# A change to a kernel

A Trainium2 kernel in raw Bass. Each change is traced through the code before it is run; then its result is given, and at the end why.

## The inputs

From the reference program:

~~~python
kernel_name = 'mk_gnn_preln_d2_gnn_r8_32d1f5'
~~~

The reference program's inputs, by name, type and shape:

~~~text
x: float32 [12500, 128]
src: int32 [200000]
dst: int32 [200000]
edge_type_4: int32 [200000]
edge_weight: float32 [200000]
L0_gnn_W1: float32 [4, 128, 128]
L0_gnn_root1: float32 [128, 128]
L0_gnn_b1: float32 [128]
L0_gnn_W2: float32 [4, 128, 128]
L0_gnn_root2: float32 [128, 128]
L0_gnn_b2: float32 [128]
L1_gnn_W: float32 [128, 128]
L1_gnn_b: float32 [128]
~~~

## The kernel

This version passes the check below. Parts that the changes do not touch are left out, as marked.

~~~python
import concourse.bass as bass
from concourse import mybir
from contextlib import ExitStack
P = 128
CG = 4
UG = 4
UC = CG * UG
RING = 4
NSLOT = RING * UC
W = 48
# ... lines 11 to 19 stand in the diff
RANGE_EPS = 1e-8
def build(nc, x, src, dst, etype, weight, W1, root1, b1, W2, root2, b2, W3, b3, out):
    fp32, bf16, i32 = mybir.dt.float32, mybir.dt.bfloat16, mybir.dt.int32
    ALU, ACT, AX = mybir.AluOpType, mybir.ActivationFunctionType, mybir.AxisListType.X
    REDUCE_MAX = bass.bass_isa.ReduceOp.max
    N, D = x.shape
    E = src.shape[0]
    R = W1.shape[0]
    RD = R * D
    NT = -(-N // P)
    last_rows = N - (NT - 1) * P
    ACC = max(NT * P, N + W)
    C = -(-E // P)
    tail_edges = E - (C - 1) * P
    NG = -(-C // CG)
    NU = -(-NG // UG)
    NI = -(-NU // RING)
    NO = NU // SE
    AO = NU // AE
    last_units = NU - (NI - 1) * RING
    last_chunks = C - (NU - 1) * UC
    CT = -(-C // P)
    MB = -(-CT // 4)
# ... lines 43 to 51 stand in the diff
    assert NT % BT == 0 and RING == XR
    assert D == P and RD == 512 and NU == NT and NT % 2 == 0 and last_units == 2 and NI > 4
    assert NG <= 512 and MB >= 4 and CT > 1 and NSLOT <= P and NG == (NU - 1) * UG + 3 and NT % 4 == 2
    table0 = nc.dram_tensor("table0", (N, D), fp32, kind="Internal").ap()
    table1 = nc.dram_tensor("table1", (NT * P, RD), fp32, kind="Internal").ap()
    table2 = nc.dram_tensor("table2", (NT * P, 2 * D), fp32, kind="Internal").ap()
    row_bytes = 4 * D
    in_bytes = [t.rearrange("n d -> (n d)").unsqueeze(0).bitcast(mybir.dt.uint8) for t in (table0, table1, table2)]
    gathered = (table0, table1.rearrange("n (r d) -> (n r) d", d=D), table2.rearrange("n (a d) -> (n a) d", d=D))
    ctx = ExitStack()
    with ctx:
        def sb(name, shape, dt=fp32):
            return ctx.enter_context(nc.sbuf_tensor(name, shape, dt))
# ... lines 65 to 72 stand in the diff
        base_i = sb("base_i", [1, NG], i32)
        first_node = sb("first_node", [P, NU * UG])
        idx = sb("idx", [P, NSLOT], i32)
        rows = sb("rows", [P, NSLOT, D])
        spare = sb("spare", [P, 2, D])
        single_src, single_type = sb("single_src", [NO, P], i32), sb("single_type", [NO, P], i32)
# ... lines 79 to 91 stand in the diff
        tile_T = sb("tile_T", [P, 2, P])
        st = sb("st", [P, 2, RD])
        gagg = st[:, 0, :]
# ... lines 95 to 101 stand in the diff
        zeros = sb("zeros", [P, P])
        row0 = sb("row0", [P, P])
        iota = sb("iota", [P, RD])
# ... lines 105 to 112 left out
        flag = sb("flag", [1, 1], i32)
        gtmp = sb("gtmp", [P, 6])
        bank = [ctx.enter_context(nc.psum_tensor(f"bank{k}", [P, 512], fp32)) for k in range(8)]
        list_ps, first_ps, base_ps, w3_ps, ext_ps, extg_ps = bank[4:8], bank[3], bank[0], bank[5], bank[6], bank[7]
        half_ps, mix_ps, wide_ps, own0_ps, turn_ps = bank[0:4], bank[4], bank[5], bank[6], bank[7]
        own_ps = turn_ps[:, P:2 * P]
        agg_ps, fin_ps, end_ps = bank[0:4], bank[4:6], bank[7]
# ... lines 120 to 126 stand in the diff
        s_cast_a, s_cast_d = sem("s_cast_a"), sem("s_cast_d")
        s_turned = sem("s_turned")
        s_copied_d, s_copied_a = sem("s_copied_d"), sem("s_copied_a")
        s_base, s_base_c = sem("s_base"), sem("s_base_c")
        s_ext, s_ext_t, s_ext_b, s_extg = sem("s_ext"), sem("s_ext_t"), sem("s_ext_b"), sem("s_extg")
        s_flag = sem("s_flag")
        s_w3, s_w3c = sem("s_w3"), sem("s_w3c")
        s_clear = sem("s_clear")
        s_step = sem("s_step")
        s_hold = sem("s_hold")
        s_idx, s_eq, s_window = sem("s_idx"), sem("s_eq"), sem("s_window")
        s_row = [[sem(f"s_row{g}_{k}") for k in range(CG - 1)] for g in range(RING * UG)]
        s_tail = [sem(f"s_tail{k}") for k in range(last_chunks)]
        s_agg, s_acc = sem("s_agg"), sem("s_acc")
        s_begun = sem("s_begun")
        s_single = [[sem(f"s_single{r}{b}") for b in range(2)] for r in range(3)]
        s_single_at = sem("s_single_at")
        s_single_list = sem("s_single_list")
        s_by_act = [sem(f"s_by_act{b}") for b in range(2)]
        s_idx_part, s_agg_part = sem("s_idx_part"), sem("s_agg_part")
        s_stats, s_mv, s_std, s_rstd, s_shift, s_norm, s_tab = (
            sem(n) for n in ("s_stats", "s_mv", "s_std", "s_rstd", "s_shift", "s_norm", "s_tab"))
        s_wide, s_half, s_sums, s_mix = (sem(n) for n in ("s_wide", "s_half", "s_sums", "s_mix"))
        s_hturn, s_hT, s_own0, s_own0_add = (sem(n) for n in ("s_hturn", "s_hT", "s_own0", "s_own0_add"))
        s_prep, s_fin, s_fin_a, s_fin_d = (sem(n) for n in ("s_prep", "s_fin", "s_fin_a", "s_fin_d"))
        s_own, s_own_sb, s_zero = sem("s_own"), sem("s_own_sb"), sem("s_zero")
        s_load = [sem(f"s_load{k}") for k in range(2)]
        s_hload = [sem(f"s_hload{k}") for k in range(2)]
        s_x, s_tabled = [sem(f"s_x{b}") for b in range(NB)], [sem("s_tabled_a"), sem("s_tabled_b")]
        s_stored = [sem("s_stored0"), sem("s_stored1")]
# ... lines 157 to 162 stand in the diff
            eng.wait_ge(s, v)
        def hold(eng, at=None):
            if not isinstance(at, int):
                eng.sem_inc(s_hold)
        def first(b, n):
            return isinstance(b, int) and b < n
# ... lines 169 to 181 left out
        def chunks_of(u):
            return UC if not isinstance(u, int) else min(UC, C - u * UC)
        def group_chunks(u, q):
            return CG if not isinstance(u, int) else min(CG, C - (u * UG + q) * CG)
        def columns(t, n=1):
# ... lines 187 to 229 stand in the diff
        def pairs_of(s):
            return len(range(s, NT // 2, 2))
        def stored_by(r, s, n):
            return 16 * ((0, NT // 2, NT // 2 + pairs_of(s))[r] + n)
# ... lines 234 to 239 left out
        def inner_of(t, s):
            return hT[:, 0, :] if isinstance(t, int) and t == NT - 1 else tile_T[:, s, :]
        def wide_row_of(t, s):
            if isinstance(t, int) and t == NT - 1:
                return sums[:, 0, :, :].rearrange("p g w -> p (g w)")[:, 0:RD]
            return st[:, s, :]
        def agg_of(u, v, q):
# ... lines 247 to 252 stand in the diff
            if b < NB - 1:
                return [(0, BT, P)]
            return [(0, BT - 1, P), (BT - 1, BT, last_rows)]
        ZB = EARLY
        TURNS = (1, 2, 0, 3)
        TABLED = [16 * sum(len(block_parts(b)) for b in bs) for bs in (range(ZB), range(ZB, NB))]
# ... lines 259 to 262 left out
        def _(eng):
            first_edges = src[0:P * P].rearrange("(p e) -> p e", e=P)
            eng.dma_start(first_f.bitcast(i32), first_edges).then_inc(s_first, 16)
# ... lines 266 to 272 left out
            for a, arr in ((1, src), (2, dst), (0, etype), (3, weight)):
                to = lists[a] if arr is weight else lists[a].bitcast(i32)
# ... lines 275 to 288 left out
            def load_pair(to, fr, t, signal):
# ... lines 290 to 293 left out
                else:
                    for k in range(2):
                        n = tile_rows(t + k)
                        eng.dma_start(to[0:n, s + k, :], fr[(t + k) * P:(t + k) * P + n, :]).then_inc(signal[s // 2], 16)
# ... lines 298 to 306 left out
            for to, fr in weights:
                eng.dma_start(to, fr).then_inc(s_weights, 16)
            last = NO * SE * UC * P
            for to, arr in ((single_src, src), (single_type, etype)):
# ... lines 311 to 317 stand in the diff
                for lo, hi, n in block_parts(b):
                    eng.dma_start(table0[(b * BT + lo) * P:(b * BT + hi - 1) * P + n, :].rearrange("(t p) d -> p t d", p=n),
                                  block(b)[0:n, lo:hi, :]).then_inc(s_tabled[b >= ZB], 16)
            for k in range(2):
                eng.wait_ge(s_tabled[k], TABLED[k])
            for t in range(0, XR, 2):
                load_pair(h_rows, table0, t, s_hload)
            def table1_out(t):
                eng.wait_ge(s_fin_a, t + 1)
                eng.dma_start(table1[t * P:(t + 1) * P, :], wide_row_of(t, t % 2)).then_inc(s_stored[t % 2], 16)
# ... lines 328 to 348 left out
            def table_stored(r):
                for s in range(2):
                    eng.wait_ge(s_stored[s], stored_by(r, s, 0))
            def out_pair(t):
                s = t // 2 % 2
                if t < NT - 2:
                    eng.wait_ge(s_fin_d, t + (NT + 2))
                    eng.dma_start(out[t * P:(t + 2) * P, :].rearrange("(a p) d -> p a d", p=P),
                                  st[:, s, 0:2 * D].rearrange("p (a d) -> p a d", a=2)).then_inc(s_stored[s], 16)
                else:
                    for k in range(2):
                        n = tile_rows(t + k)
                        eng.wait_ge(s_fin_d, t + k + (NT + 1))
                        eng.dma_start(out[(t + k) * P:(t + k) * P + n, :], st[0:n, s, k * D:(k + 1) * D]).then_inc(s_stored[s], 16)
                if t + XR < NT:
                    load_x2(t + XR)
            def single_rows(r, j, lo, hi):
                n = single_number(r, j)
                if lo == 0:
# ... lines 368 to 374 stand in the diff
                        else:
                            eng.wait_ge(s_agg, (r0 - 1) * NU + u + 1)
                numbers, table = single_at[r], in_bytes[r]
                to = single_buffer(n).bitcast(mybir.dt.uint8)
                for p in range(lo, hi, OB):
                    found = nc.values_load_multi_w_load_instructions(
                        numbers[j:j + 1, p:p + OB], engines=(mybir.EngineType.SP,), min_val=0,
                        max_val=table.shape[1] - row_bytes,
                        skip_runtime_bounds_check_because="the lists name nodes of the graph alone")[1]
                    for k in range(OB):
                        eng.dma_start(to[p + k:p + k + 1, :], table[0:1, bass.ds(found[k], row_bytes)]
                                      ).then_inc(s_single[r][n % 2], 16)
            def singles(r, u):
                if u < 2:
# ... lines 389 to 397 stand in the diff
                if u > 2:
                    table1_out(u - 3)
                    if u % 2 == 0 and u < NT:
# ... lines 401 to 421 left out
        def _(eng):
# ... lines 423 to 430 left out
            def gather(table, slot, signal):
                eng.indirect_dma_start(
                    out=rows[:, slot, :], out_offset=None, in_=table[:, :],
                    in_offset=bass.IndirectOffsetOnAxis(ap=idx[:, slot:slot + 1], axis=0)).then_inc(signal, 16)
            def gather_unit(table, r, i, v):
# ... lines 436 to 441 left out
                for k in range(chunks_of(u)):
                    if halves and k == HC:
# ... lines 444 to 450 stand in the diff
            eng.wait_ge(s_flag, 1)
            narrow = eng.value_load(flag[0:1, 0:1], min_val=0, max_val=1)
            def table_ready(r):
                if r == 0:
                    for k in range(2):
                        eng.wait_ge(s_tabled[k], TABLED[k])
                else:
                    for s in ((1, 0) if r == 1 else (0, 1)):
                        eng.wait_ge(s_stored[s], stored_by(r, s, 0))
# ... lines 460 to 462 left out
            def general(r):
                table_ready(r)
                with eng.Fori(0, C) as c:
                    eng.wait_ge(s_gidx, c + (r * C + 1))
# ... lines 467 to 479 left out
        def _(eng):
# ... lines 481 to 486 left out
            def table_rows(b, last):
# ... lines 488 to 490 left out
                for lo, hi, n in block_parts(b):
                    for t in range(lo, hi):
                        a = block(b)[0:n, t, :]
                        ins = normalise(a, a, b % 2, t)
# ... lines 495 to 501 left out
            part = lists[0][0:C - full, full:full + P]
# ... lines 503 to 542 left out
            def finish0(t, s, n):
# ... lines 544 to 548 left out
                if t < NT - 1:
                    wait(eng, s_stored[s], n * 16)
                eng.activation(wide_row_of(t, s), wide_of(t)[:, :], ACT.Copy).then_inc(s_fin_a, 1)
            def finish1(t, v, n, events):
# ... lines 553 to 555 left out
                if not isinstance(t, int):
                    eng.wait_ge(s_stored[v // 2], n * 16 + stored_by(1, 0, 0))
                normalise(st[:, v // 2, s * 2 * D:s * 2 * D + D], fin_of(t, s)[:, 0:D], s, 0).then_inc(s_fin_a, 1)
            def finish1_last(events):
                t = NT - 2
                h = t // 2 % 2
                root_of_var(t + events, 0, 2)
# ... lines 563 to 568 stand in the diff
                    eng.activation(sums[:, v % 2, 2 * h:2 * h + w, :].rearrange("p g w -> p (g w)"),
                                   half_ps[v % 2 * 2 + h][:, 0:w * RW], ACT.Copy).then_inc(s_sums, 1)
                def unit(i, v):
                    u = i * RING + v
                    for q in range(UG):
                        n = group_chunks(u, q) if first(u, RING) else 0
# ... lines 575 to 583 left out
                        if n:
                            eng.wait_ge(s_shift, NB + g + 1)
                            for k in range(n):
                                slot = rows[:, v * UC + q * CG + k, :]
                                ins = normalise(slot, slot, p, k)
                            ins.then_inc(s_norm, 1)
                        if q == UG - 1 and u == 0:
# ... lines 591 to 596 stand in the diff
                units(unit)
                sums_out(NU - 1, NU - 1, 0, 2)
                sums_out(NU - 1, NU - 1, 1, NG - (NU - 1) * UG - 2)
                eng.wait_ge(s_acc, NG)
                eng.wait_ge(s_own0_add, NT)
                prep(0, NT - 2, (NT - 2) % 2)
                prep(0, NT - 1, (NT - 1) % 2)
                for t in range(NT - 3, NT):
# ... lines 605 to 645 stand in the diff
                    with eng.Fori(0, C) as c:
                        with eng.Fori(0, NT) as v:
                            event = c * NT + v + 1
                            eng.wait_ge(s_gagg, event)
                            eng.activation(gagg, agg_ps[0][:, :], ACT.Copy).then_inc(s_gagg_sb, 1)
                eng.wait_ge(s_gacc, (r + 1) * C * NT)
# ... lines 652 to 666 left out
            with eng.Else():
                for r in range(3):
                    general(r)
# ... lines 670 to 676 stand in the diff
                return (s_copied_a, t + 1 + (MB if a == 3 else 0)) if a in (0, 3) else (s_copied_d, (a - 1) * MB + t + 1)
            cast = ((s_cast_a, 1), (s_cast_d, 1), (s_cast_d, 2), (s_list[3], 16 * LIST_LOADS))
            for n in range(4 * MB):
                a, t4 = TURNS[n // MB], n % MB
                if n == 3 * MB:
                    eng.wait_ge(s_const_d, N_CONST_D)
                    eng.wait_ge(s_copied_d, 2 * MB)
                    eng.matmul(base_ps[:, 0:NG], row0[:, :], key_col[:, 0:C:CG], start=True, stop=True).then_inc(s_base, 1)
# ... lines 685 to 688 left out
                for t in range(4 * t4, min(4 * t4 + 4, CT)):
                    k = min(P, C - t * P)
                    ins = eng.transpose(list_ps[n % 4][:, (t % 4) * P:(t % 4) * P + k], lists[a][0:k, t * P:(t + 1) * P],
                                        ident[0:k, 0:k])
                ins.then_inc(s_turned, 1)
# ... lines 694 to 705 left out
            def mix(rhs, w):
                for k in range(R):
                    ins = eng.matmul(mix_ps[:, 0:w], W1s[:, k, :], rhs(k), start=(k == 0), stop=(k == R - 1))
# ... lines 709 to 750 left out
            def first_round():
# ... lines 752 to 754 left out
                def unit(i, v):
                    u = i * RING + v
                    for q in range(UG):
                        h = q // 2
                        if q in groups_of(u):
# ... lines 760 to 762 left out
                            for k in range(n):
# ... lines 764 to 773 left out
                                ins = eng.matmul(half_ps[v % 2 * 2 + h][:, q % 2 * RW:(q % 2 + 1) * RW], chunk_rows(0, u, q * CG + k),
                                                 wide[:, v % 2, q * CG + k, :], start=(k == 0), stop=(k == n - 1))
                                if k == 0:
                                    ins.then_inc(s_begun, 1)
                            if q % 2 == 1 or q == groups_of(u)[-1]:
                                ins.then_inc(s_half, 1)
# ... lines 780 to 786 left out
                    if u < NU - 1:
                        own0(u, v % 2)
                        if not first(u, 2):
                            finish0(u - 2, v % 2, (v - 2) % XR)
                units(unit)
                mix_unit(NU - 1, NU - 1, NG - (NU - 1) * UG)
                for t in range(NT - 3, NT):
# ... lines 794 to 799 stand in the diff
                    if u < RING:
                        if r > 1:
                            eng.wait_ge(s_acc, r * NG)
                        eng.wait_ge(s_window, u * 2 + ((r - 1) * 2 * NU + 2))
                    for q in groups_of(u):
# ... lines 805 to 807 left out
                        for k in range(n):
                            slot = v * UC + q * CG + k
                            wait_rows(eng, r, u, q * CG + k)
                            if k == CG - 1 and q == UG - 1 and RING - 1 <= u < NU - 1:
                                eng.wait_ge(s_window, u * 2 + ((r - 1) * 2 * NU + 4))
                            ins = eng.matmul(agg_of(u, v, q)[:, q * W:(q + 1) * W], chunk_rows(r, u, q * CG + k), window[:, slot, :],
                                             start=(k == 0), stop=(k == n - 1))
                            if k == 0:
                                ins.then_inc(s_begun, 1)
                        if q == groups_of(u)[-1]:
                            ins.then_inc(s_agg, 1)
                        if u == NU - 1 and q == LASTQ - 1:
# ... lines 820 to 831 stand in the diff
                    hold(eng)
                    with eng.Fori(0, NT) as v:
                        event = c * NT + v + (r * C * NT + 1)
                        eng.wait_ge(s_gwindow, event)
                        if r == 0:
                            eng.matmul(agg_ps[0][:, :], rows[:, 0, :], gwindow, start=True, stop=True).then_inc(s_gagg, 1)
                            eng.wait_ge(s_gagg_sb, event)
                            mix(lambda k: gagg[:, k * P:(k + 1) * P], P).then_inc(s_gmix, 1)
                        else:
                            eng.matmul(mix_ps[:, 0:P], rows[:, 0, :], gwindow[:, 0:P], start=True, stop=True).then_inc(s_gmix, 1)
# ... lines 842 to 854 left out
            with eng.Else():
                eng.wait_ge(s_clear, 1)
                eng.sem_inc(s_half, 2 * NU)
                eng.sem_inc(s_agg, 2 * NU)
# ... lines 859 to 861 left out
        def _(eng):
            steps = [0]
            def link(ins):
                steps[0] += 1
# ... lines 866 to 872 stand in the diff
            eng.memset(zeros[:, :], 0.0).then_inc(s_const_d, 1)
            eng.memset(row0[0:1, :], 1.0).then_inc(s_const_d, 1)
            eng.wait_ge(s_first_t, 1)
            for u in range(RING):
                eng.tensor_copy(idx[:, u * UC:(u + 1) * UC], first_ps[:, u * UC:(u + 1) * UC]).then_inc(s_idx, 1)
            def mean_and_var(e, p, sources):
                hold(eng, e)
                for k, rows_k in enumerate(sources):
                    ins = eng.bn_stats(stats[0:rows_k.shape[0], p, k, :], rows_k)
                ins.then_inc(s_stats, 1)
                eng.wait_ge(s_stats, e + 1)
                hold(eng, e)
                for k, rows_k in enumerate(sources):
                    n = rows_k.shape[0]
                    ins = eng.bn_aggr(mv[0:n, p, k, :], stats[0:n, p, k, :])
                ins.then_inc(s_mv, 1)
# ... lines 889 to 901 left out
            for a in (1, 2):
                eng.wait_ge(s_list[a], 16 * LIST_LOADS)
                eng.tensor_copy(lists[a][:, 0:full], lists[a][:, 0:full].bitcast(i32))
                part = lists[a][0:C - full, full:full + P]
# ... lines 906 to 963 left out
            eng.tensor_copy(W3T[:, :], w3_ps[:, 0:P])
            eng.tensor_copy(b3row[:, :], w3_ps[:, P:P + D]).then_inc(s_w3c, 1)
# ... lines 966 to 980 stand in the diff
            narrow = eng.value_load(flag[0:1, 0:1], min_val=0, max_val=1)
            def codes():
                link(eng.scalar_tensor_tensor(out=code_col[:, :], in0=src_col[:, :], scalar=float(R), in1=type_col[:, :],
                                              op0=ALU.mult, op1=ALU.add))
            def bases(u, n):
                return nc.values_load_multi_w_load_instructions(
                    base_i[0:1, bass.ds(u * UG, n)], engines=(mybir.EngineType.DVE,), min_val=0, max_val=N - 1,
                    skip_runtime_bounds_check_because="the lists name nodes of the graph alone")[1]
            def add(r, g, base, sums_ps):
                a = acc[:, bass.ds(base, W)]
                if r > 0 or g % UG or g < RING * UG:
                    wait(eng, s_acc, g + r * NG)
                eng.tensor_tensor(a, a, sums_ps, ALU.add).then_inc(s_acc, 1)
# ... lines 994 to 1040 left out
            def take_idx(c, v, n, r=0):
                to, of = idx[:, v * UC:v * UC + n], src_col[:, c:c + n]
# ... lines 1043 to 1047 left out
            def half_idx(u, h, signal):
                eng.wait_ge(s_half, u * 2 + h + 1)
                lo, c = u * UC + h * HC, (u + RING) * UC + h * HC
                eng.tensor_copy(idx[:, lo:lo + HC], src_col[:, c:c + HC]).then_inc(signal, 1)
            def first_round():
# ... lines 1053 to 1065 left out
                def unit(i, v):
                    u = i * RING + v
                    for q in range(UG):
# ... lines 1069 to 1075 left out
                        if n:
# ... lines 1077 to 1085 left out
                            for k in range(n):
                                c = u * UC + (q * CG + k)
                                ins = eng.tensor_scalar(wide[:, v % 2, q * CG + k, :], iota[:, 0:RW], key0[:, bass.ds(c, 1)],
                                                        sw_col[:, bass.ds(c, 1)], ALU.is_equal, ALU.mult)
                            ins.then_inc(s_wide, 1)
# ... lines 1091 to 1096 left out
                        if q == 1 and u > RING and u + RING - 1 < NU:
                            eng.wait_ge(s_half, u * 2)
                            take_idx(u * UC + (RING - 1) * UC, (v - 1) % RING, chunks_of(u + RING - 1))
                        if q == 2 and not first(u, 1):
                            adds(u - 1, v - 1, UG)
                        if q == 3 and not n:
                            eng.wait_ge(s_acc, u * UG)
# ... lines 1104 to 1109 stand in the diff
                    lo, n = h * HC, min(HC, n - h * HC)
                    slots = window[:, v * UC + lo:v * UC + lo + n, :]
                    part = u * 2 + ((r - 1) * 2 * NU + h + 1)
                    wait(eng, s_window, part - 1)
                    eng.tensor_tensor(match_ps[:, 0:n, :], iota_ps.unsqueeze(1).to_broadcast([P, n, W]),
                                      rel[:, bass.ds(c + lo, n)].unsqueeze(2).to_broadcast([P, n, W]),
                                      ALU.is_equal).then_inc(s_eq, 1)
                    eng.wait_ge(s_eq, part)
                    eng.tensor_tensor(slots, match_ps[:, 0:n, :],
                                      wt[:, bass.ds(c + lo, n)].unsqueeze(2).to_broadcast([P, n, W]),
                                      ALU.mult).then_inc(s_window, 1)
                if r == 1:
                    eng.wait_ge(s_half, 2 * NU)
# ... lines 1123 to 1130 left out
                def unit(i, v):
# ... lines 1132 to 1134 left out
                    c = u * UC + RING * UC
                    if r == 2 and u > 1 and u % 2 == 0:
                        stored_out(u - 2)
# ... lines 1138 to 1145 stand in the diff
                        eng.wait_ge(s_agg_part, r)
                    if ahead:
                        take_idx(c, v, n, r)
                    for q in groups_of(u):
                        if u == NU - 1 and q == LASTQ:
                            eng.wait_ge(s_agg, r * NU)
                        add(r, u * UG + q, base[q], agg_of(u, v, q)[:, q * W:(q + 1) * W])
# ... lines 1153 to 1166 left out
            def general(r):
# ... lines 1168 to 1175 left out
                with eng.Fori(0, C) as c:
                    start, at, wt, ty, ok, key = (gtmp[:, k:k + 1] for k in range(6))
# ... lines 1178 to 1182 left out
                    with eng.Fori(0, NT) as v:
                        event = c * NT + v + (r * C * NT + 1)
                        so_far = done + v * per + pre
# ... lines 1186 to 1242 left out
~~~

## The check

Each version is built for the chip and then run in the instruction-level simulator with its race detector on. The run must end, and the outputs must be finite and agree with the reference within bounds. A version can fail by a data race, a semaphore race, a deadlock, NaN or inf, wrong values, a read of memory that it has not written, or a refusal by the build. The simulator fills memory that was never written with NaN and refuses most reads of bytes that still belong to an earlier tile. The race detector takes semaphore waits and drains, with what follows from them, as order. Queue order serves between TensorE's matmuls and transposes, except in the row-tile case below; on another engine it does not order a compute instruction's write after an earlier compute instruction's read, whatever the distance. It also counts as data races, when nothing orders them, two engines on one PSUM bank and 32-partition quadrant, reads included; two matmuls from different row tiles of one tiling mode into one bank and quadrant; and two Pool instructions in which different Q7 cores both read or both write the same 16 partitions, the cores being counted from each operand's start partition. A wait on an engine's compute instruction covers its earlier compute instructions. Most reads of SBUF or PSUM bytes last written under another tensor's name are refused, padding included.

## Change 1, to the kernel above

~~~diff
--- before.py
+++ after.py
@@ -11,9 +11,12 @@
 XR = 4
 BT = 7
 EARLY = 6
-OB = 8
-SE = 4
-AE = 8
+OB = 16
+SE = 3
+AE = 4
+AF = (3, 1)
+CF = 2
+SF = (3, 0, 0)
 LEAD = 2
 SETTLED = 12
 LN_EPS = 1e-5
@@ -43,9 +46,10 @@
     RW = R * W
     NB = NT // BT
     RAW = RING * UG
-    SK = UC - CG
+    SK, AK, DK = UC - CG, UC - 2 * CG, CG
     LASTQ = NG - (NU - 1) * UG - 1
     WIN = max(2 * UC * RW, 4 * CT * P)
+    SHARED = NT * P + NSLOT * W
     full = (CT - 1) * P
     rest = C - full - 1
     LIST_LOADS = (CT > 1) + (rest > 0) + 1 + (tail_edges < P)
@@ -65,8 +69,11 @@
         def sem(name):
             return ctx.enter_context(nc.semaphore(name))
         acc = sb("acc", [P, ACC])
-        src_col, code_col = sb("src_col", [P, C], i32), sb("code_col", [P, C], i32)
-        key_col, rel, key0 = sb("key_col", [P, C]), sb("rel", [P, C]), sb("key0", [P, C])
+        src_col, rel = sb("src_col", [P, C], i32), sb("rel", [P, C])
+        shared = sb("shared", [P, SHARED])
+        nodes = shared[:, 0:NT * P]
+        code_col = shared[:, 0:C].bitcast(i32)
+        key_col, key0 = shared[:, C:2 * C], shared[:, 2 * C:3 * C]
         type_col = sb("type_col", [P, C], bf16)
         w_col, sw_col = sb("w_col", [P, C]), sb("sw_col", [P, C])
         base_f = sb("base_f", [P, NG])
@@ -79,13 +86,14 @@
         spare_a = sb("spare_a", [P, 2, D])
         act_src, act_type = sb("act_src", [AO, P], i32), sb("act_type", [AO, P], i32)
         act_at = [sb(f"act_at{r}", [AO, P], i32) for r in range(2)]
+        col_src = [sb(f"col_src{k}", [NO, P], i32) for k in range(SE)]
         single_at = [sb(f"single_at{r}", [NO, P], i32) for r in range(3)]
-        win = sb("win", [P, WIN])
+        win = shared[:, SHARED - WIN:SHARED]
         wide = win[:, 0:2 * UC * RW].rearrange("p (a c w) -> p a c w", a=2, w=RW)
-        window = win[:, 0:NSLOT * W].rearrange("p (s w) -> p s w", w=W)
+        window = shared[:, NT * P:SHARED].rearrange("p (s w) -> p s w", w=W)
         gwindow = win[:, 0:RD]
         lists = [win[:, a * CT * P:(a + 1) * CT * P] for a in range(4)]
-        sums = sb("sums", [P, 2, UG, RW])
+        sums = shared[:, 3 * C:3 * C + 2 * UG * RW].rearrange("p (a g w) -> p a g w", a=2, g=UG)
         x_rows = sb("x_rows", [P, XR, D])
         h_rows = sb("h_rows", [P, XR, D])
         hT = sb("hT", [P, 2, P])
@@ -95,7 +103,9 @@
         first_f = st[:, 1, 0:P]
         W1s, W2s = sb("W1s", [P, R, D]), sb("W2s", [P, R, D])
         W3s, W3T = sb("W3s", [P, D]), sb("W3T", [P, D])
+        spare_d = hT
         root1s, root2s = sb("root1s", [P, D]), sb("root2s", [P, D])
+        cols = W1s
         b1s, b2s = sb("b1s", [P, 1]), sb("b2s", [P, 1])
         b3z, b3row = sb("b3z", [P, D]), sb("b3row", [P, D])
         ident = sb("ident", [P, P])
@@ -120,7 +130,7 @@
         HC = UC // 2
         iota_ps = bank[6][:, 0:W]
         match_ps = bank[6][:, 64:64 + HC * W].rearrange("p (c w) -> p c w", w=W)
-        s_first, s_first_f, s_first_t = sem("s_first"), sem("s_first_f"), sem("s_first_t")
+        s_first, s_first_t = sem("s_first"), sem("s_first_t")
         s_list = [sem(f"s_list{k}") for k in range(4)]
         s_weights = sem("s_weights")
         s_const, s_const_d = sem("s_const"), sem("s_const_d")
@@ -157,6 +167,9 @@
         s_gidx, s_grow = sem("s_gidx"), sem("s_grow")
         s_gs, s_gwindow, s_gagg, s_gagg_sb, s_gmix, s_gacc = (
             sem(n) for n in ("s_gs", "s_gwindow", "s_gagg", "s_gagg_sb", "s_gmix", "s_gacc"))
+        s_node_turn, s_node_T = s_gidx, s_grow
+        s_cols_a, s_turn_a, s_rows_a = s_gs, s_gwindow, s_gagg
+        s_cols_d, s_turn_d, s_rows_d = s_gagg_sb, s_gmix, s_gacc
         def wait(eng, s, v):
             if isinstance(v, int) and v <= 0:
                 return
@@ -187,43 +200,60 @@
             return acc[:, bass.ds(t * P, n * P)]
         def rows_signal(u, k):
             return s_tail[k] if u == NU - 1 else s_row[u % RING * UG + k // CG][min(k % CG, CG - 2)]
-        def by_sp(r, u):
-            return u % SE == SE - 1 and (r > 0 or u >= SE)
-        def is_single(r, u, k=SK):
-            return k == SK and (by_sp(r, u) or by_act(r, u))
-        def by_act(r, u):
-            return r > 0 and u % AE == 1 and AE < u < AO * AE
-        def act_number(r, u):
-            return (r - 1) * (AO - 1) + u // AE - 1
+        def by_sp(r, u, k):
+            return k == SK and u % SE == SE - 1 and SF[r] <= u // SE < NO
+        def by_act(r, u, k):
+            return r < 2 and k == AK and u % AE == 1 and AF[r] <= u // AE < AO
+        def col_of_act(r, u, k):
+            return r == 2 and k == AK and u % SE < SE - 1 and CF <= u // SE < NO
+        def col_of_dve(r, u, k):
+            return r == 2 and k == DK and u % SE == SE - 1 and CF <= u // SE < NO
+        def act_cols(u):
+            return (u // SE - CF) * (SE - 1) + u % SE
+        def dve_cols(u):
+            return u // SE - CF
+        def fetched(r, u, k):
+            return by_sp(r, u, k) or by_act(r, u, k) or col_of_act(r, u, k) or col_of_dve(r, u, k)
+        def act_number(r, j):
+            return (0, AO - AF[0])[r] + j - AF[r]
+        def act_buffer(r, u):
+            return act_number(r, u // AE) % 2
         def single_number(r, j):
-            return r * NO + j - 1
+            return sum(NO - SF[p] for p in range(r)) + j - SF[r]
         def single_buffer(n):
             return spare[:, n % 2, :]
-        def single_gathers(r, u):
+        def gathers_so_far(r, u, k):
             units_so_far = [(p, w) for p in range(r + 1) for w in range(u % RING, NU - 1 if p < r else u + 1, RING)]
-            return 16 * sum(not is_single(p, w) for p, w in units_so_far)
+            return 16 * sum(not fetched(p, w, k) for p, w in units_so_far)
         def wait_rows(eng, r, u, k):
             if u == NU - 1:
                 eng.wait_ge(s_tail[k], 16 * (r + 1))
-            elif is_single(r, u, k) and by_act(r, u):
-                n = act_number(r, u)
-                eng.wait_ge(s_by_act[n % 2], 16 * P * (n // 2 + 1))
-            elif is_single(r, u, k):
+            elif by_act(r, u, k):
+                eng.wait_ge(s_by_act[act_buffer(r, u)], 16 * P * (act_number(r, u // AE) // 2 + 1))
+            elif by_sp(r, u, k):
                 n = single_number(r, u // SE)
-                so_far = len(range(n, single_number(r, 0 if r else 1) - 1, -2))
+                so_far = len(range(n, single_number(r, SF[r]) - 1, -2))
                 eng.wait_ge(s_single[r][n % 2], 16 * P * so_far)
-            elif k == SK:
-                eng.wait_ge(rows_signal(u, k), single_gathers(r, u))
+            elif col_of_act(r, u, k):
+                eng.wait_ge(s_rows_a, act_cols(u) + 1)
+            elif col_of_dve(r, u, k):
+                eng.wait_ge(s_rows_d, dve_cols(u) + 1)
+            elif k in (SK, AK, DK):
+                eng.wait_ge(rows_signal(u, k), gathers_so_far(r, u, k))
             elif k % CG < CG - 1:
                 v = u % RING
                 per_round = NI if v < last_units - 1 else NI - 1
                 both = 2 if k % CG == CG - 2 else 1
                 eng.wait_ge(s_row[v * UG + k // CG][k % CG], 16 * both * (r * per_round + u // RING + 1))
         def chunk_rows(r, u, k):
-            if is_single(r, u, k) and by_act(r, u):
-                return spare_a[:, act_number(r, u) % 2, :]
-            if is_single(r, u, k):
+            if by_act(r, u, k):
+                return spare_a[:, act_buffer(r, u), :]
+            if by_sp(r, u, k):
                 return single_buffer(single_number(r, u // SE))
+            if col_of_act(r, u, k):
+                return spare_a[:, act_cols(u) % 2, :]
+            if col_of_dve(r, u, k):
+                return spare_d[:, dve_cols(u) % 2, :]
             return rows[:, u % RING * UC + k, :]
         def paced(r, u, k):
             return k % CG == 1 and (r > 0 or u >= SETTLED)
@@ -247,6 +277,12 @@
             return agg_ps[v + 1] if u == NU - 1 and q == LASTQ else agg_ps[v]
         def wide_of(t):
             return half_ps[t - (NT - 2)] if isinstance(t, int) and t >= NT - 2 else wide_ps
+        def node_ps(t):
+            return bank[7][:, (1 + t % 2) * P:(2 + t % 2) * P]
+        def cols_ps(k):
+            return bank[7][:, (1 + k) * P:(2 + k) * P]
+        def node_rows(t):
+            return st[:, t % XR // 2, t % 2 * 2 * D:t % 2 * 2 * D + D]
         def block(b):
             return acc[:, b * BT * P:(b + 1) * BT * P].rearrange("p (t d) -> p t d", d=D)
         def block_parts(b):
@@ -311,7 +347,10 @@
                 eng.dma_start(to[:, :], arr[0:last].rearrange("(j c e) -> j c e", c=SE * UC, e=P)[:, (SE - 1) * UC + SK, :]
                               ).then_inc(s_single_list, 16)
             for to, arr in ((act_src, src), (act_type, etype)):
-                eng.dma_start(to[:, :], arr[0:AO * AE * UC * P].rearrange("(j c e) -> j c e", c=AE * UC, e=P)[:, UC + SK, :]
+                eng.dma_start(to[:, :], arr[0:AO * AE * UC * P].rearrange("(j c e) -> j c e", c=AE * UC, e=P)[:, UC + AK, :]
+                              ).then_inc(s_single_list, 16)
+            for k in range(SE):
+                eng.dma_start(col_src[k][:, :], src[0:last].rearrange("(j c e) -> j c e", c=SE * UC, e=P)[:, k * UC + (AK if k < SE - 1 else DK), :]
                               ).then_inc(s_single_list, 16)
             for b in range(NB):
                 eng.wait_ge(s_tab, b + 1)
@@ -368,7 +407,7 @@
                     if n == 0:
                         eng.wait_ge(s_single_at, 7)
                     elif n > 1:
-                        r0, j0 = divmod(n - 1, NO)
+                        r0, j0 = [(p, i) for p in range(r + 1) for i in range(SF[p], NO if p < r else j)][-2]
                         u = j0 * SE + SE - 1
                         if r0 == 0:
                             eng.wait_ge(s_half, 2 * u + 2)
@@ -389,9 +428,10 @@
                     if r > 0:
                         single_rows(r, 0, u * P // 2, (u + 1) * P // 2)
                 else:
-                    j, part = divmod(u + 2, SE)
-                    if 0 < j < NO:
-                        single_rows(r, j, part * P // SE, (part + 1) * P // SE)
+                    j, part = divmod(u + 1, SE)
+                    if max(SF[r], 1) <= j < NO:
+                        lo, hi = (p * (P // OB) // SE * OB for p in (part, part + 1))
+                        single_rows(r, j, lo, hi)
             for u in range(NU):
                 if u % 2 == 0 and 2 <= u < NT - 2:
                     next_h(u - 1)
@@ -444,7 +484,7 @@
                         eng.wait_ge(s_idx, u + 1)
                     if paced(r, u, k):
                         eng.wait_ge(s_begun, u * UG + k // CG + (r * NG + 1 - LEAD))
-                    if not is_single(r, u, k):
+                    if not fetched(r, u, k):
                         gather(table, v * UC + k, rows_signal(u, k))
             for v in range(RING):
                 gather_unit(x, 0, 0, v)
@@ -563,6 +603,35 @@
                 eng.wait_ge(s_shift, t + (events + 1))
                 for k in range(2):
                     normalise(st[:, h, k * 2 * D:k * 2 * D + D], fin_of(t + k, k)[:, 0:D], 0, k).then_inc(s_fin_a, 1)
+            def act_rows(r, u, lo, hi):
+                j, part = divmod(u + AE - 1, AE)
+                if r > 1 or not AF[r] <= j < AO:
+                    return
+                n, b = act_number(r, j), act_buffer(r, j * AE + 1)
+                if part == 0 and lo == 0:
+                    if j == AF[r]:
+                        eng.wait_ge(s_single_at, 7)
+                        for s in range(2):
+                            if r == 0:
+                                eng.wait_ge(s_tabled[s], TABLED[s])
+                            else:
+                                eng.wait_ge(s_stored[s], stored_by(r, s, 0))
+                    before = [(p, i) for p in range(r + 1) for i in range(AF[p], AO if p < r else j)]
+                    if len(before) > 1:
+                        p, i = before[-2]
+                        if p == 0:
+                            eng.wait_ge(s_half, 2 * (i * AE + 1) + 2)
+                        else:
+                            eng.wait_ge(s_agg, (p - 1) * NU + i * AE + 2)
+                table = in_bytes[r]
+                for e in range(part * P // AE + lo, part * P // AE + hi, OB):
+                    found = nc.values_load_multi_w_load_instructions(
+                        act_at[r][j:j + 1, e:e + OB], engines=(mybir.EngineType.Activation,), min_val=0,
+                        max_val=table.shape[1] - row_bytes,
+                        skip_runtime_bounds_check_because="the lists name nodes of the graph alone")[1]
+                    for k in range(OB):
+                        eng.dma_start(spare_a[e + k:e + k + 1, b, :].bitcast(mybir.dt.uint8),
+                                      table[0:1, bass.ds(found[k], row_bytes)]).then_inc(s_by_act[b], 16)
             def first_round():
                 def sums_out(u, v, h, w):
                     eng.wait_ge(s_half, u * 2 + (h + 1))
@@ -591,6 +660,8 @@
                             own_turned(u, v % 2)
                         if q == 2 and u == 1:
                             clear_early()
+                        if q % 2 == 1:
+                            act_rows(0, u, q // 2 * OB, (q // 2 + 1) * OB)
                         if q == UG - 1 and not first(u, 2):
                             eng.wait_ge(s_acc, u * UG)
                             prep(0, u - 2, v % 2)
@@ -605,41 +676,63 @@
                     wide_out(t, t % 2, t // 2)
                 for t in range(NT - 3, NT):
                     own_out(t)
-            def act_rows(r, u):
-                j, part = divmod(u + AE - 1, AE)
-                if not 0 < j < AO:
+            def nodes_out(t):
+                eng.wait_ge(s_node_turn, t + 1)
+                eng.activation(nodes[:, t * P:(t + 1) * P], node_ps(t), ACT.Copy).then_inc(s_node_T, 1)
+            def columns_in(j, k, lo, hi):
+                if not CF <= j < NO:
                     return
-                n = act_number(r, j * AE + 1)
-                if part == 0:
-                    if j == 1:
-                        eng.wait_ge(s_single_at, 7)
-                        for s in range(2):
-                            eng.wait_ge(s_stored[s], stored_by(r, s, 0))
-                    if n > 1:
-                        r0, j0 = divmod(n - 2, AO - 1)
-                        eng.wait_ge(s_agg, r0 * NU + (j0 + 1) * AE + 2)
-                table = in_bytes[r]
-                for p in range(part * P // AE, (part + 1) * P // AE, OB):
-                    found = nc.values_load_multi_w_load_instructions(
-                        act_at[r - 1][j:j + 1, p:p + OB], engines=(mybir.EngineType.Activation,), min_val=0,
-                        max_val=table.shape[1] - row_bytes,
+                n = act_cols(j * SE + k)
+                if lo == 0:
+                    if n == 0:
+                        eng.wait_ge(s_node_T, NT)
+                    wait(eng, s_turn_a, n - 1)
+                for b in range(lo, hi):
+                    at = nc.values_load_multi_w_load_instructions(
+                        col_src[k][j:j + 1, b * OB:(b + 1) * OB], engines=(mybir.EngineType.Activation,), min_val=0, max_val=N - 1,
                         skip_runtime_bounds_check_because="the lists name nodes of the graph alone")[1]
-                    for k in range(OB):
-                        eng.dma_start(spare_a[p + k:p + k + 1, n % 2, :].bitcast(mybir.dt.uint8),
-                                      table[0:1, bass.ds(found[k], row_bytes)]).then_inc(s_by_act[n % 2], 16)
+                    for e in range(OB):
+                        ins = eng.activation(cols[:, k, b * OB + e:b * OB + e + 1], nodes[:, bass.ds(at[e], 1)], ACT.Copy)
+                if hi == P // OB:
+                    ins.then_inc(s_cols_a, 1)
+            def columns_turned(u):
+                if not col_of_act(2, u, AK):
+                    return
+                n = act_cols(u)
+                if n > 1:
+                    eng.wait_ge(s_agg, NU + u - SE + 1)
+                eng.wait_ge(s_turn_a, n + 1)
+                eng.activation(spare_a[:, n % 2, :], cols_ps(n % 2), ACT.Copy).then_inc(s_rows_a, 1)
+            def column_blocks(u):
+                if u % SE == 2:
+                    columns_in(u // SE + 2, 0, 0, 5)
+                elif u % SE == 0:
+                    columns_in(u // SE + 1, 0, 5, 8)
+                    columns_in(u // SE + 1, 1, 0, 3)
+                else:
+                    columns_in(u // SE + 1, 1, 3, 8)
+                columns_turned(u + 2)
             def fast(r):
                 def unit(i, v):
                     u = i * RING + v
+                    act_rows(r, u, 0, P // AE)
                     if r == 1 and not first(u, 2):
                         finish1(u - 2, (u - 2) % XR, (u - 2) // XR, NB + RAW)
                     if not first(u, 1):
                         eng.wait_ge(s_acc, u * UG + (r * NG + UG) if not isinstance(u, int) else r * NG + min(u * UG + UG, NG))
                         prep(r, u - 1, (v - 1) % 2)
-                    act_rows(r, u)
+                    if r == 1 and not first(u, 4):
+                        nodes_out(u - 4)
+                    if r == 2:
+                        column_blocks(u)
                 units(unit)
                 prep(r, NT - 1, (NT - 1) % 2)
                 if r == 1:
+                    nodes_out(NT - 4)
+                    nodes_out(NT - 3)
                     finish1_last(NB + RAW)
+                    nodes_out(NT - 2)
+                    nodes_out(NT - 1)
             def general(r):
                 if r == 0:
                     clear_early()
@@ -670,7 +763,7 @@
         @program.tensor
         def _(eng):
             eng.wait_ge(s_const, 2)
-            eng.wait_ge(s_first_f, 1)
+            eng.wait_ge(s_first, 17)
             eng.transpose(first_ps[:, 0:P], first_f, ident[:, :]).then_inc(s_first_t, 1)
             def copied(n):
                 a, t = TURNS[n // MB], n % MB
@@ -794,6 +887,18 @@
                     wide_in(t, t % 2)
                 for t in range(NT - 3, NT):
                     own_in(t, t % 2, t % XR)
+            def turn_nodes(t):
+                eng.wait_ge(s_fin_a, NT + t + 1)
+                wait(eng, s_node_T, t - 1)
+                eng.transpose(node_ps(t), node_rows(t), ident[:, :]).then_inc(s_node_turn, 1)
+            def turn_act(n):
+                wait(eng, s_rows_a, n - 1)
+                eng.wait_ge(s_cols_a, n + 1)
+                eng.transpose(cols_ps(n % 2), cols[:, n % 2, :], ident[:, :]).then_inc(s_turn_a, 1)
+            def turn_dve(n):
+                wait(eng, s_rows_d, n)
+                eng.wait_ge(s_cols_d, n + 1)
+                eng.transpose(cols_ps(2), cols[:, 2 + n % 2, :], ident[:, :]).then_inc(s_turn_d, 1)
             def fast(r):
                 def unit(i, v):
                     u = i * RING + v
@@ -820,12 +925,23 @@
                             ins.then_inc(s_agg_part, 1)
                         if q == 1 and not first(u, 2):
                             finish(r, u - 2, v % 2)
+                        if q == 1 and col_of_act(r, u + 2, AK):
+                            turn_act(act_cols(u + 2))
+                        if q == 1 and col_of_dve(r, u + 2, DK):
+                            turn_dve(dve_cols(u + 2))
+                        if q == 2 and r == 1 and not first(u, 3):
+                            turn_nodes(u - 3)
                 if r == 1:
                     eng.wait_ge(s_sums, 2 * NU)
                     eng.wait_ge(s_fin_a, NT)
                 units(unit)
+                if r == 1:
+                    turn_nodes(NT - 3)
                 for t in range(NT - 2, NT):
                     finish(r, t, t % 2)
+                if r == 1:
+                    turn_nodes(NT - 2)
+                    turn_nodes(NT - 1)
             def general(r):
                 with eng.Fori(0, C) as c:
                     eng.wait_ge(s_grow, c * 16 + (r * C * 16 + 16))
@@ -866,7 +982,7 @@
                 ins.then_inc(s_step, 1)
                 eng.wait_ge(s_step, steps[0])
             eng.wait_ge(s_first, 16)
-            eng.tensor_copy(first_f, first_f.bitcast(i32)).then_inc(s_first_f, 1)
+            eng.tensor_copy(first_f, first_f.bitcast(i32)).then_inc(s_first, 1)
             link(eng.memset(row0[:, :], 0.0))
             link(eng.memset(b3z[:, :], 0.0))
             eng.memset(eps[:, :], LN_EPS).then_inc(s_const_d, 1)
@@ -966,15 +1082,15 @@
             def clear_rest():
                 eng.wait_ge(s_tabled[1], TABLED[1])
                 eng.memset(acc[:, ZB * BT * P:ACC], 0.0).then_inc(s_zero, 1)
-            eng.wait_ge(s_single_list, 64)
+            eng.wait_ge(s_single_list, 64 + 16 * SE)
             eng.tensor_scalar(single_at[0][:, :], single_src[:, :], float(row_bytes), None, ALU.mult).then_inc(s_single_at, 1)
             eng.tensor_scalar(single_at[2][:, :], single_src[:, :], float(2 * row_bytes), None, ALU.mult).then_inc(s_single_at, 1)
             eng.tensor_scalar(single_at[1][:, :], single_type[:, :], float(row_bytes), None, ALU.mult).then_inc(s_single_at, 1)
-            eng.tensor_scalar(act_at[1][:, :], act_src[:, :], float(2 * row_bytes), None, ALU.mult).then_inc(s_single_at, 1)
-            eng.tensor_scalar(act_at[0][:, :], act_type[:, :], float(row_bytes), None, ALU.mult).then_inc(s_single_at, 1)
+            eng.tensor_scalar(act_at[0][:, :], act_src[:, :], float(row_bytes), None, ALU.mult).then_inc(s_single_at, 1)
+            eng.tensor_scalar(act_at[1][:, :], act_type[:, :], float(row_bytes), None, ALU.mult).then_inc(s_single_at, 1)
             eng.wait_ge(s_single_at, 5)
-            eng.scalar_tensor_tensor(out=act_at[0][:, :], in0=act_src[:, :], scalar=float(R * row_bytes),
-                                     in1=act_at[0][:, :], op0=ALU.mult, op1=ALU.add).then_inc(s_single_at, 1)
+            eng.scalar_tensor_tensor(out=act_at[1][:, :], in0=act_src[:, :], scalar=float(R * row_bytes),
+                                     in1=act_at[1][:, :], op0=ALU.mult, op1=ALU.add).then_inc(s_single_at, 1)
             eng.scalar_tensor_tensor(out=single_at[1][:, :], in0=single_src[:, :], scalar=float(R * row_bytes),
                                      in1=single_at[1][:, :], op0=ALU.mult, op1=ALU.add).then_inc(s_single_at, 1)
             eng.wait_ge(s_flag, 1)
@@ -1104,6 +1220,32 @@
                             add_own0(u - 1)
                 units(unit)
                 adds(NU - 1, NU - 1, NG - (NU - 1) * UG)
+            def columns_in(u, lo, hi):
+                j = (u + 3 - u % SE) // SE
+                if not CF <= j < NO:
+                    return
+                n = dve_cols(j * SE)
+                if u % SE == 0 and lo == 0:
+                    if n == 0:
+                        eng.wait_ge(s_node_T, NT)
+                    wait(eng, s_turn_d, n - 1)
+                for b in range(u % SE * 3 + lo, min(u % SE * 3 + hi, P // OB)):
+                    at = nc.values_load_multi_w_load_instructions(
+                        col_src[SE - 1][j:j + 1, b * OB:(b + 1) * OB], engines=(mybir.EngineType.DVE,), min_val=0, max_val=N - 1,
+                        skip_runtime_bounds_check_because="the lists name nodes of the graph alone")[1]
+                    for e in range(OB):
+                        ins = eng.tensor_scalar(cols[:, 2 + n % 2, b * OB + e:b * OB + e + 1], nodes[:, bass.ds(at[e], 1)],
+                                                1.0, None, ALU.mult)
+                if u % SE == SE - 1 and hi == 3:
+                    ins.then_inc(s_cols_d, 1)
+            def columns_turned(u):
+                if not col_of_dve(2, u, DK):
+                    return
+                n = dve_cols(u)
+                if n > 1:
+                    eng.wait_ge(s_agg, NU + u - 2 * SE + 1)
+                eng.wait_ge(s_turn_d, n + 1)
+                eng.tensor_copy(spare_d[:, n % 2, :], cols_ps(2)).then_inc(s_rows_d, 1)
             def fast(r):
                 wt = sw_col if r < 2 else w_col
                 def weigh(c, v, h, n, u):
@@ -1138,8 +1280,13 @@
                     elif r == 2 and u > 0:
                         loaded_x2(u - 1)
                     base = bases(u, len(groups_of(u)))
+                    if r == 2:
+                        columns_in(u, 0, 1)
                     if not first(u, 2):
                         finish(u - 2, (u - 2) % XR, (u - 2) // XR)
+                    if r == 2:
+                        columns_in(u, 1, 3)
+                        columns_turned(u + 2)
                     if u < NU - 1:
                         eng.wait_ge(s_agg, u + ((r - 1) * NU + 1))
                     else:
~~~

### Trace

1. The diff, hunk by hunk.
- Constants: OB 16, SE 3, AE 4, and new AF, CF, SF.
- AK=8 and DK=4 join SK=12. SHARED is added.
- code_col, key_col, key0, sums, win, window and nodes become views of `shared`.
- col_src is added; spare_d aliases hT, and cols aliases W1s.
- s_first absorbs s_first_f. Six pairs of names reuse the s_g* semaphores.
- The fetch predicates and buffer numbers are rewritten.
- node_ps and cols_ps are placed in bank 7, columns 128 to 512.
- SP: new list loads and a new single_rows schedule. Pool: gathers skip `fetched`.
- ACT: act_rows moves to rounds 0 and 1; nodes_out, columns_in and columns_turned are new.
- PE: turn_nodes, turn_act and turn_dve are new.
- DVE: the address tables, columns_in and columns_turned.

2. Sizes. The asserts (NT a multiple of 7, NT%4==2, MB>=4, NG<=512) give NT=98. C is 1561 to 1564, CT=13, RW=192. WIN=6656 and SHARED=12544+3072=15616. `win` starts at 8960. With C=1563 the three columns end at 4689 and sums end at 6225, so these do not meet win. In round 0 wide[:,1] spans 12032 to 15104 and window starts at 12544. Round 1 windows come after `eng.wait_ge(s_half, 2 * NU)`, so wide has been read by then.

3. Space. The printed tensors, in bytes per partition: acc 50192, src_col and rel 12504, shared 62464, the type and weight columns 15630, rows 32768, st and weights about 12 KB, the rest smaller. The total is about 207730 against about 212,800. Lines 105 to 112 are left out, so the exact total cannot be closed; about 5 KB remains for stats and small columns.

4. s_first. The DMA adds 16, DVE waits for 16 and adds 1, and PE waits for 17. Only the full sum reaches 17. Closed.

5. Does nodes overwrite live data? ACT writes tile 0 at round 1, unit 4. The last wide row is in sums[:,0]; its store is covered because act_rows(1, 1, ...) waits both s_stored totals first. Reads of wide are earlier on PE than turn_nodes, which nodes_out waits for. Whether round 1's take_idx reads code_col lies in lines left out; its printed source is src_col.

6. act_rows. In round 0, j=3 runs at units 9 to 12 in blocks of 16 rows, for use at 13. Buffer n waits on n-2: i=j-2, s_half>=2*(4i+1)+2, the end of that unit. In round 1, j=3 takes before[-2]=(1,1), so s_agg>=6, the end of unit 5. The first two of round 1 take (0,22) and (0,23). Counts are 2048*(n//2+1). Closed.

7. SP: j,part=divmod(u+1,3), with row limits 0,32,80,128. The list at [-2] gives n-2. s_single_list totals 64+48=112, as SP issues seven loads. act_at[1] is built after s_single_at>=5. The byte addresses are multiples of 512, so fp32 holds them. Closed.

8. Column fetch in round 2. For unit 6 (n=0), ACT fills blocks 0–4 at unit 2 and 5–7 at unit 3. PE turns at unit 4, q==1, and ACT copies through columns_turned(6) at unit 4. For unit 7 (n=1), the blocks come at units 3 and 4, the turn at PE unit 5, the copy at ACT unit 5. spare_a reuse waits s_agg of unit u-3, which is n-2. DVE blocks are 3, 3 and 2, and the last trip still defines `ins`. Data buffers and progress hold, and no cycle appears.

9. hT as spare_d: round 0's last inner_of read is PE own_in(97), ahead of turn_dve(0) on PE, whose semaphore DVE awaits. cols over W1s: ACT and DVE first wait s_node_T>=NT, which follows PE past every mix. Closed.

10. Bank 7. Is each PE write there ordered against the ACT read of the neighbouring columns? `cols_ps(k)` returns `bank[7][:, (1 + k) * P:(2 + k) * P]`: all three buffers lie in one bank, over all four quadrants. The Trainium skill's PSUM page says a different address in the same bank and quadrant still collides.
turn_act(1) at PE unit 5 waits `wait(eng, s_rows_a, n - 1)`, which is 0 and is skipped, and s_cols_a>=2. ACT issues that second s_cols_a at unit 4 in columns_in(2,1,3,8), before columns_turned(6) performs copy 0. Neither wait covers copy 0, which reads cols_ps(0) while turn 1 writes cols_ps(1).

11. Could another wait cover it? At q==1, unit 5, PE runs finish(2, 3), which naturally needs prep(2, 3). ACT does that prep in unit 4, before column_blocks(4), so it precedes copy 0 and proves nothing about it. The printed wait on s_rows_a>=1 belongs to unit 6's chunk 8, after turn_act(1). finish's own waits are left out, but tile 3's results do not require ACT's copy 0.

12. The same shape occurs earlier, in round 1. node_ps(t) alternates within bank 7. PE at unit 4, q==2 runs turn_nodes(1): s_fin_a>=NT+2, and s_node_T>=0 is skipped. ACT at unit 4 runs nodes_out(0) after finish1(2) and prep(1, 3), reading columns 128–255. s_fin_a for t=1 came at ACT unit 3, before that read. For t=50 the wait is s_node_T>=49, covering reads 0 to 48, while read 49 stays open. Only s_node_T>=t would cover it.

13. DVE adds more: its copy of cols_ps(2) waits for its own transpose only, and turn_act never waits on s_rows_d. ACT's and DVE's reads of bank 7 have no mutual wait either.

14. Forecast. Addresses, counts and buffer reuse check out. The fault met first is step 12: a PE transpose into bank 7 with ACT's read of the other half unordered, repeated in round 2 with three engines. No printed wait closes it, so a PSUM bank race is expected. The remaining uncertainty is a wait inside the omitted finish code.

Verdict before the run: it fails with a data race (chance of passing: 22 in 100).

### Result

The version failed with a data race.

~~~text
PsumBankConflict: PSUM bank conflict (core 0): Activation READ(bank7) and the earlier PE WRITE(bank7) both use PSUM bank 7, partitions 0-31, and nothing orders them: the earlier instruction is PE instruction #4257 and engine Activation is only synchronized with PE instructions through #4256.
Prior Instruction I-134866 :  PE Matmult wait:S[s_grow]>=93 out=[dt.float32@bank7_set+128:[[512, 128], [1, 128]]] in=[dt.float32@ident_set:[[128, 128], [1, 128]], dt.float32@st_set+512:[[1024, 128], [1, 128]]] start_tensor_calc=True stop_tensor_calc=True is_transpose=True tile_size=(128, 128) tile_position=(0, 0)  update:S[s_gidx]++1
Current Instruction I-71833 : ACT Activation wait:S[s_gidx]>=94 out=[dt.float32@shared_set+11904:[[15616, 128], [1, 128]]] in=[dt.float32@bank7_set+256:[[512, 128], [1, 128]], 0, 1, 0] func=ActivationFunctionType.Copy  update:S[s_grow]++1
~~~

## Trying a fix

ACT's `nodes_out(93)` (offset 11904 is 93 * 128, s_gidx>=94) reads bank 7 beside PE's `turn_nodes(94)` (s_grow>=93). Step 12 names this pair of functions, but earlier units are ordered: ACT's s_acc wait covers the whole unit, whose last s_agg follows the turn. In unit 97 the last group is q == 2, so its s_agg precedes the turn. Waiting for t everywhere would deadlock PE before q == 3; only turns from NT - 4 on can wait for it. The tail's finish, which likely writes `end_ps` in bank 7, needs read 95 finished, and turn 96 both normalisations. In round 2, steps 10 and 13 hold: `turn_act` must await the previous ACT copy and earlier DVE copies, and `turn_dve` both preceding ACT copies.

~~~diff
--- before.py
+++ after.py
@@ -890,11 +890,13 @@
             def turn_nodes(t):
                 eng.wait_ge(s_fin_a, NT + t + 1)
-                wait(eng, s_node_T, t - 1)
+                wait(eng, s_node_T, t if t >= NT - 4 else t - 1)
                 eng.transpose(node_ps(t), node_rows(t), ident[:, :]).then_inc(s_node_turn, 1)
             def turn_act(n):
-                wait(eng, s_rows_a, n - 1)
+                wait(eng, s_rows_a, n)
+                wait(eng, s_rows_d, n // (SE - 1))
                 eng.wait_ge(s_cols_a, n + 1)
                 eng.transpose(cols_ps(n % 2), cols[:, n % 2, :], ident[:, :]).then_inc(s_turn_a, 1)
             def turn_dve(n):
+                wait(eng, s_rows_a, (n + 1) * (SE - 1))
                 wait(eng, s_rows_d, n)
                 eng.wait_ge(s_cols_d, n + 1)
@@ -938,7 +940,9 @@
                 if r == 1:
                     turn_nodes(NT - 3)
+                    eng.wait_ge(s_node_T, NT - 2)
                 for t in range(NT - 2, NT):
                     finish(r, t, t % 2)
                 if r == 1:
+                    eng.wait_ge(s_fin_a, 2 * NT)
                     turn_nodes(NT - 2)
                     turn_nodes(NT - 1)
~~~

The tail now alternates each turn with ACT's read, and finish 97 stands apart from both. In round 2 every bank 7 transpose follows the previous copy on ACT or DVE, which also separates those two engines' reads. Each added wait asks for a copy from an earlier unit, or for ACT work needing no later PE instruction, so no cycle appears. No space is added. Omitted finish and prep code, and round 2 itself, remain the risk. Chance of passing: 73 in 100.

The patched version passed the check.

The passing run confirms the last-unit order and shows no deadlock. The patched version was not run on a chip. The patch cures the fault: the overlap that it takes away, of a bank 7 transpose with an earlier copy out of that bank, is what the rule forbids. The waits for `NT - 2` and `2 * NT` rest partly on a guess at left-out uses of `end_ps`. Those two, and the round 2 waits, were not tested alone and are not proven necessary.

## Why change 1 failed

The deciding rule is in the message and the Trainium skill's PSUM page: a PE write and an ACT read on one bank and quadrant collide even at disjoint columns, so a chip could return wrong data whenever they overlap. Separate column ranges in `node_ps` protect nothing against that collision. Before the change these two accesses did not exist: `node_ps`, `turn_nodes` and `nodes_out` all came with it.

The trace in hindsight. Step 12 decided it, with the rule from step 10: right bank, engines and weak wait, but wrong trips. Step 12's "read 49 stays open" is false. At unit 53 ACT first waits `s_acc` >= NG + 216, which follows `turn_nodes(50)`, and the next transpose waits for read 49. Its unit 4 example closes the same way, with NG + 20. "Only s_node_T>=t would cover it" is false: `s_acc` covers every four-group unit. Step 14's "No printed wait closes it" is false for round 1's four-group units. The failing run stopped before the round 2 copies of steps 10 and 13. Printed lines leave them open, and the patched version adds `s_rows_a` and `s_rows_d` waits there. Step 13's "waits for its own transpose only" is false from the third DVE copy on, which also waits for `s_agg`; that wait orders the reuse of `spare_d`, not the reads of bank 7. Steps 3 and 11 rested partly on left-out lines. Step 1's "Six pairs" is a miscount: eight new names reuse `s_g*` semaphores. Step 2's asserts also admit NT = 126; the row length 15616 of `shared` in the message fixes 98.

To carry over. When two engines alternate halves of one PSUM bank, trace the order through every indirect semaphore, and again in the short last unit, where an increment can move ahead of the access it used to follow.
